# A change to a kernel

A Trainium2 kernel in raw Bass. Each change is traced through the code before it is run; then its result is given, and at the end why.

## The kernel

This version passes the check below. Parts that the changes do not touch are left out, as marked.

~~~python
from contextlib import ExitStack
import concourse.bass as bass
from concourse import mybir
F32 = mybir.dt.float32
F32R = mybir.dt.float32r
I32 = mybir.dt.int32
ALU = mybir.AluOpType
ACT = mybir.ActivationFunctionType
AX = mybir.AxisListType.X
ds = bass.ds
P = 128
BANK = 512
B, T, D = 4, 256, 512
NC = 1601
DC = D // P
TT = T // P
# ... lines 17 to 19 left out
H1, KV1, HD1 = 16, 4, 96
S1 = float(HD1) ** -0.5
G = 4
NG = H0 // G
GC = G * T
QT = GC // P
R, NE = 32, 8
WK = KV1 * HD1
WV = WK + HD0
L1 = T
NK = T + NC
# ... lines 31 to 37 left out
class Chain:
    def __init__(self, engine, sem, per, b=0):
        self.engine, self.sem, self.n = engine, sem, 0
        self.base = b * per + ONE if per else 0
    def mark(self, ins):
        self.n += 1
        ins.then_inc(self.sem, 1)
# ... lines 45 to 47 left out
def layernorm(dve, chain, out, x, st, mv, v, t, u, y, pause=lambda: None, between=lambda: None):
# ... lines 49 to 53 left out
    chain.mark(dve.tensor_scalar(v[:, 0:1], mv[:, 0, 1:2], EPS, None, ALU.add))
    chain.link(dve.bn_aggr(mv[:, 1, :], st[:, 1, :]))
    chain.link(dve.tensor_scalar(v[:, 1:2], mv[:, 1, 1:2], EPS, None, ALU.add))
    chain.link(dve.tensor_scalar(t[:, :].bitcast(I32), v[:, :].bitcast(I32), 1, None, ALU.logical_shift_right))
    chain.link(dve.tensor_scalar(y[:, :].bitcast(I32), t[:, :].bitcast(I32), -1.0, RSQRT_GUESS, ALU.mult, ALU.add))
    for _ in range(3):
        pause()
        chain.link(dve.tensor_tensor(t[:, :], y[:, :], y[:, :], ALU.mult))
        chain.link(dve.scalar_tensor_tensor(u[:, :], t[:, :], -0.5, v[:, :], ALU.mult, ALU.mult))
        chain.link(dve.scalar_tensor_tensor(y[:, :], u[:, :], 1.5, y[:, :], ALU.add, ALU.mult))
    last = None
    for i in range(TT):
        between()
        last = dve.tensor_scalar(out[:, i, :], x[:, i, :], mv[:, i, 0:1], y[:, i:i + 1], ALU.subtract, ALU.mult)
# ... lines 68 to 71 left out
def shift_rows(dve, rows, turned, negid):
    return dve.tensor_tensor(rows.rearrange("p (j m) -> p j m", j=QT),
                             turned.rearrange("p (o m) -> p o m", o=1).broadcast_to([QT, QT, P]),
                             negid[:, :].rearrange("p (j o) -> p j o", o=1).broadcast_to([QT, QT, P]), ALU.mult)
def build(nc, A, out):
    q_scr = nc.dram_tensor("q_scr", (B, 2, H1 * HD1, T), F32, kind="Internal").ap()
    k_scr = nc.dram_tensor("k_scr", (B, 2, KV1 * HD1, NK), F32, kind="Internal").ap()
    v_scr = nc.dram_tensor("v_scr", (B, 2, P, KT1, WK), F32, kind="Internal").ap()
# ... lines 80 to 86 stand in the diff
        ident = sb("ident", [P, P])
        negid = sb("negid", [QT, QT])
        ps = ctx.enter_context(nc.psum_tensor("ps", [P, 8 * BANK], F32))
        ln = {n: sb(f"ln_{n}", s) for n, s in
              (("st", [P, TT, 6]), ("mv", [P, TT, 2]), ("v", [P, TT]), ("t", [P, TT]), ("u", [P, TT]), ("y", [P, TT]))}
        w1T = sb("w1T", [P, DC, D])
        home = [sb(f"home{i}", [P, n], F32R) for i, n in enumerate((NK + 1, 2 * GC, NK + 1))]
        with ExitStack() as early:
            def weight(name, cols, dt=F32R):
                return early.enter_context(nc.sbuf_tensor(name, [P, DC, cols], dt))
            wkvh, wkvl = weight("wkvh", WV + WK), weight("wkvl", WV + WK)
            wqh, wql = weight("wqh", H1 * HD1), weight("wql", H1 * HD1)
            w0T = weight("w0T", D, F32)
            small = {n: early.enter_context(nc.sbuf_tensor(n, shape, F32)) for n, shape in
                     (("bias0", [P, D]), ("wqd", [P, DC, LQ]), ("wqk", [LQ, H0, 3 * HD0]), ("wvu", [P, NG * 2, 2, HD0 + 1]),
                      ("cq", [LQ, T]))}
            context_products(nc, A, ident, negid, ps, ln, home, wkvh, wkvl, wqh, wql, w0T, w1T, *small.values(),
# ... lines 104 to 110 stand in the diff
    TILES = [3, 3, 3, 4]
    NP = len(SIZES)
    N = B * NP
    KB = WK // P
    NW = 4
    F_Q, F_0, F_1, F_O, F_END = 6, 18, 22, 26, 42
    XW = SIZES[-1] + 1
    C0 = 3 * HD0
    with ExitStack() as ctx:
        def sb(name, shape, dt=F32):
            return ctx.enter_context(nc.sbuf_tensor(name, shape, dt))
        def sem(name):
            return ctx.enter_context(nc.semaphore(name))
        cnat = sb("cnat", [P, 3, 3, D])
        ctail = sb("ctail", [P, D])
        xa = sb("xa", [P, TT, D])
        xh, xl = [[home[i][:, 0:DC * XW].rearrange("p (c m) -> p c m", c=DC), sb(name, [P, DC, XW], F32R)]
                  for i, name in ((1, "xh"), (2, "xl"))]
        kst = [home[0][:, 0:4 * XW].rearrange("p (j r m) -> p j r m", j=2, r=2)[:, j] for j in range(2)] +             [sb("kst", [P, 2, XW], F32R)]
# ... lines 130 to 132 left out
        wrow = sb("wrow", [P, NW, D])
        wd = sb("wd", [P, DC, HD0])
        w0i = sb("w0i", [P, DC, D], I32)
        w0s = sb("w0s", [P, DC, D // P])
        w0z = sb("w0z", [P, DC, D // P])
# ... lines 138 to 158 left out
        def groups(n):
# ... lines 160 to 166 left out
            order = [("k", n, 0), ("c", n - 1), ("k", n, 1), ("k", n, 2)]
# ... lines 168 to 174 left out
        def last_reader(g):
            kind = g[0]
# ... lines 177 to 179 left out
        at, count = {}, {"act": 0, "dve": 0}
# ... lines 181 to 184 left out
        order = list(at)
# ... lines 186 to 189 left out
        def read(g):
            return done[last_reader(g)], at[g][1]
# ... lines 192 to 202 left out
        def _(sp):
            def load_w(w):
# ... lines 205 to 215 left out
                else:
                    r, kv = divmod(w - F_O, KV1)
# ... lines 218 to 232 left out
            def store_c(n):
                b, p = divmod(n, NP)
                sp.wait_ge(*read(("c", n)))
# ... lines 236 to 242 left out
            def load_small(n):
                if n == 1:
                    sp.dma_start(w0i[:, :, :], A["L0_ffn_weight_q"].rearrange("(a p) i -> p a i", p=P)).then_inc(w_0, 16)
                    sp.dma_start(w0s[:, :, :], A["L0_ffn_scale"].rearrange("(a p) i -> p a i", p=P)).then_inc(w_0, 16)
                    sp.dma_start(w0z[:, :, :], A["L0_ffn_zero_point"].rearrange("(a p) i -> p a i", p=P)).then_inc(w_0, 16)
                elif n == 2:
                    sp.dma_start(xa[:, :, :], A["x"][0].rearrange("(t p) d -> p t d", p=P)).then_inc(xa_in, 16)
                    sp.dma_start(wqd[:, :, :], A["L0_xattn_Wq_d"].rearrange("(c p) n -> p c n", p=P)).then_inc(w_small, 16)
                    sp.dma_start(bias0[:, :], A["L0_ffn_bias"].rearrange("(a n) -> a n", a=1).to_broadcast([P, D]))\
                        .then_inc(w_small, 16)
                elif n == 3:
                    for r in range(3):
                        sp.dma_start(wqk[:, :, r * HD0:(r + 1) * HD0],
                                     A["L0_xattn_W_qk"].rearrange("l (h e) -> l h e", e=HD0)).then_inc(w_small, 16)
# ... lines 257 to 267 left out
            for n in range(N):
# ... lines 269 to 272 left out
                for j in range(KB):
                    r0 = L1 + p * 3 * P
                    sp.wait_ge(*read(("k", n, j)))
                    sp.dma_start(k_scr[b, :, j * P:(j + 1) * P, r0:r0 + SIZES[p]].rearrange("r p m -> p r m"),
# ... lines 277 to 280 left out
                    load_w(w)
                for t in range(TILES[p]):
                    sp.wait_ge(*read(("v", n, t)))
                    for w in weights_of(n)[t:t + 1]:
                        if w >= F_O:
# ... lines 286 to 292 stand in the diff
                sp.dma_start(v_scr[b, :, :, k0:k0 + 3, :].rearrange("r p k e -> p r (k e)"),
                             vst[:, :, 0:3, :].bitcast(F32).rearrange("p r k e -> p r (k e)")).then_inc(v_st, 16)
                if TILES[p] == 4:
                    m = rows_in(n, 3)
                    sp.dma_start(v_scr[b, :, 0:m, KT1 - 1, :].rearrange("r p e -> p r e"), vst[0:m, :, 3, :].bitcast(F32))\
# ... lines 298 to 307 left out
        def _(pool):
            ready = Chain(pool, const, 0)
            ready.link(pool.memset(ident[:, :], 0.0))
            ready.link(pool.affine_select(out=ident[:, :], in_=ident[:, :], compare_op=ALU.not_equal, fill=1.0,
# ... lines 312 to 317 left out
            ready.link(pool.memset(negid[:, :], 0.0))
# ... lines 319 to 321 left out
        def _(pe):
            def open_bank(g):
                n = at[g][0]
                if n >= 4:
                    pe.wait_ge(*read(order[n - 4]))
                return bank_of(g)
            def turn(n):
# ... lines 329 to 331 left out
                pe.wait_ge(ctx_in[s], 16 * sum(1 + (TILES[m % NP] == 4) for m in range(s, n + 1, 3)))
# ... lines 333 to 351 left out
            def keys_of(n, j):
                out = open_bank(("k", n, j))
                if n == 0:
                    pe.wait_ge(*read(("w", j)))
# ... lines 356 to 366 left out
            def values_of(n, t):
                out = open_bank(("v", n, t))
                if n == 0 and t == 0:
                    pe.wait_ge(*read(("w", F_Q - 1)))
# ... lines 371 to 378 left out
            def turn_c(n):
                out = open_bank(("c", n))
                for t in range(TILES[n % NP]):
                    pe.wait_ge(*read(("v", n, t)))
# ... lines 383 to 394 left out
            def latent_queries():
                out = open_bank(("cq",))
                pe.wait_ge(*read(("x", 1)))
# ... lines 398 to 421 left out
        def _(act):
            act.dma_start(wd[:, :, :], A["L0_xattn_Wkv_d"].rearrange("(c p) n -> p c n", p=P)).then_inc(w_d, 16)
            def piece_hi(n):
# ... lines 425 to 427 left out
                for half in range(2):
                    act.wait_ge(tp, DC * n + 2 * half + 2)
                    src = ps[:, 2 * half * BANK:(2 * half + 2) * BANK].rearrange("p (c m) -> p c m", c=2)
                    act.copy(xh[n % 2][:, 2 * half:2 * half + 2, 0:k], src[:, :, 0:k]).then_inc(xh_done, 1)
            def weight(w):
                src = bank_of(("w", w)).rearrange("p (c m) -> p c m", c=DC)
                if w < F_0:
# ... lines 435 to 437 left out
                    act.copy(dst, src).then_inc(w_hi, 1)
                elif w < F_1:
                    act.wait_ge(*turned(("w", w)))
                    act.copy(w0T[:, :, (w - F_0) * P:(w - F_0 + 1) * P], src).then_inc(done["act"], 1)
                elif w >= F_O:
# ... lines 443 to 445 left out
                    act.copy(wo_out[:, w % 2, 0, :], bank_of(("w", w))[0:HD1, :]).then_inc(w_hi, 1)
            def keys_hi(n, j):
# ... lines 448 to 450 left out
                act.copy(kst[j][:, 0, 0:SIZES[n % NP]], bank_of(("k", n, j))[:, 0:SIZES[n % NP]]).then_inc(k_hi, 1)
            def values_hi(n, t):
# ... lines 453 to 456 left out
                act.copy(vst[0:m, 0, t, :], bank_of(("v", n, t))[0:m, HD0:WV]).then_inc(v_hi, 1)
            def c_copy(n):
# ... lines 459 to 461 left out
                act.copy(cs[:, 0:SIZES[n % NP]], bank_of(("c", n))[0:C0, 0:SIZES[n % NP]]).then_inc(c_hi, 1)
            for n in range(N + 1):
                for g in groups(n):
                    if g[0] == "w":
                        weight(g[1])
                        if g[1] == 0:
                            piece_hi(0)
                            act.wait_ge(w_d, 16)
                            act.copy(wkvh[:, :, WK:WK + HD0], wd[:, :, :]).then_inc(wd_hi, 1)
# ... lines 471 to 480 left out
                    elif g[0] == "cq":
                        act.wait_ge(*turned(g))
                        act.copy(cq[:, :], bank_of(g)[0:LQ, 0:T]).then_inc(done["act"], 1)
# ... lines 484 to 486 left out
        def _(dve):
# ... lines 488 to 502 left out
            def weight(w):
                src = bank_of(("w", w)).rearrange("p (c m) -> p c m", c=DC)
                if w < F_0:
# ... lines 506 to 510 left out
                    dve.tensor_tensor(lo, src, hi, ALU.subtract).then_inc(done["dve"], 1)
                elif F_1 <= w < F_O:
                    dve.wait_ge(*turned(("w", w)))
                    dve.tensor_copy(w1T[:, :, (w - F_1) * P:(w - F_1 + 1) * P], src).then_inc(done["dve"], 1)
                elif w >= F_O:
                    dve.wait_ge(w_hi, F_0 + w - F_O + 1)
                    dve.tensor_tensor(wo_out[:, w % 2, 1, :], bank_of(("w", w))[0:HD1, :], wo_out[:, w % 2, 0, :],
                                      ALU.subtract).then_inc(done["dve"], 1)
# ... lines 519 to 537 left out
            def group(n, g):
                if g[0] == "w":
                    weight(g[1])
                    if g[1] == 0:
                        piece_lo(0)
                        dve.wait_ge(wd_hi, 1)
                        dve.tensor_tensor(wkvl[:, :, WK:WK + HD0], wd[:, :, :], wkvh[:, :, WK:WK + HD0],
                                          ALU.subtract).then_inc(wd_lo, 1)
# ... lines 546 to 563 left out
def latent_attention_and_ffn(nc, A, ident, negid, ps, ln, home, wkvh, wkvl, wqh, wql, w0T, bias0, wqd, wqk, wvu, cq,
                             cst_scr, cv_scr, q_scr, k_scr, v_scr, x_scr):
    S = B * NG
# ... lines 567 to 571 left out
    NI = QT * len(cuts)
# ... lines 573 to 575 left out
    NQ, NKL = H1 * HD1 // T, -(-WK // T)
# ... lines 577 to 579 left out
    with ExitStack() as ctx:
        def sb(name, shape, dt=F32):
            return ctx.enter_context(nc.sbuf_tensor(name, shape, dt))
        def sem(name):
            return ctx.enter_context(nc.semaphore(name))
# ... lines 585 to 616 left out
        def maxima(s, first, end):
# ... lines 618 to 686 left out
        at, order, count = {}, [], {"act": 0, "dve": 0}
# ... lines 688 to 695 left out
        def read(g):
            return (row_done, g[1] + 1) if g[0] == "row" else (done[last_reader(g)], at[g][1])
# ... lines 698 to 702 left out
        def _(sp):
# ... lines 704 to 710 left out
            def load_rows(b, dst, sem):
                sp.dma_start(dst, A["x"][b].rearrange("(t p) d -> p t d", p=P)).then_inc(sem, 16)
            def store_x(e):
                sp.wait_ge(xn_done, 2 * e + 2)
                sp.dma_start(x_scr[e], x[:, e % 2, :, :].rearrange("p a d -> p (a d)")).then_inc(x1_st, 16)
            def store_qkv(e):
                for u in range(NU):
                    sp.wait_ge(*read(("q", e, u)))
# ... lines 719 to 729 left out
            def load_first_group():
                sp.wait_ge(s_mm, (B - 1) * NG * KT)
                for part, (dst, k) in enumerate(((home[0], k0_in), (home[2], k0_in))):
                    sp.dma_start(dst[0:HD1, 0:NK].bitcast(F32), k_scr[0, part, 0:HD1, :]).then_inc(k[part], 16)
                    sp.dma_start(home[1][0:HD1, part * GC:(part + 1) * GC].bitcast(F32).rearrange("d (g t) -> d g t", g=G),
                                 q_scr[0, part, 0:G * HD1, :].rearrange("(g d) t -> d g t", g=G)).then_inc(q0_in[part], 16)
# ... lines 736 to 770 left out
        def _(pe):
# ... lines 772 to 803 left out
            def latents(out, e, u):
                if u == 0:
                    pe.wait_ge(*read(("xt", e, 1, 1)))
                if u < NQ + NKL:
                    wh, wl, m0 = (wqh, wql, u * T) if u < NQ else (wkvh, wkvl, (u - NQ) * T)
# ... lines 809 to 822 left out
            def ring_item(g):
                n, out = at[g][0], bank_of(g)
                if n >= RB:
                    pe.wait_ge(*read(order[n - RB]))
                if g[0] == "max":
# ... lines 828 to 830 left out
                    if i == 0 and s < S:
                        pe.wait_ge(*read(("a", b, 2 * grp + 1)))
# ... lines 833 to 858 left out
                elif g[0] == "cq":
                    pe.wait_ge(*read(("xat", g[1], 1)))
                    for c in range(DC):
                        mm = pe.matmul(out[0:LQ, 0:T], wqd[:, c, :], xaT[:, c, :], start=(c == 0), stop=(c == DC - 1))
                elif g[0] == "a":
                    if g[1] and g[2] == 0:
                        pe.wait_ge(*read(("cq", g[1])))
# ... lines 866 to 871 left out
                elif g[0] == "ffn":
                    if g[2] == 0:
                        pe.wait_ge(*read(("xt", g[1], 0, 0)))
                        pe.wait_ge(*read(("xt", g[1], 0, 1)))
# ... lines 876 to 894 left out
        def _(act):
# ... lines 896 to 903 left out
            def copy_o(s):
# ... lines 905 to 907 left out
                act.copy(osb[:, :], bank(OB)).then_inc(o_done, 1)
            def ring_item(g):
# ... lines 910 to 913 left out
                if g[0] == "xat":
                    act.copy(xaT[:, 2 * g[2]:2 * g[2] + 2, :], src.rearrange("p (c m) -> p c m", c=2)).then_inc(done["act"], 1)
                elif g[0] == "cq":
                    act.copy(cq[:, :], src[0:LQ, 0:T]).then_inc(done["act"], 1)
                elif g[0] == "a":
                    act.copy(ast[0:HD1, g[2] * BANK:(g[2] + 1) * BANK], src[0:HD1, :]).then_inc(ahi, 1)
                elif g[0] == "xt":
                    dst = (xth if g[2] else xT)[:, 2 * g[3]:2 * g[3] + 2, :]
                    act.copy(dst, src.rearrange("p (c m) -> p c m", c=2)).then_inc(xth_done if g[2] else done["act"], 1)
                else:
# ... lines 924 to 926 left out
                    act.copy(qst[:, u % 2, 0, 0:width(u)].bitcast(F32R), src[:, 0:width(u)]).then_inc(qhi, 1)
# ... lines 928 to 941 left out
        def _(dve):
# ... lines 943 to 955 left out
            def attended(s, src):
# ... lines 957 to 968 left out
                dve.wait_ge(*read(("raise", s)))
                dve.wait_ge(step_f, chain.n)
                for t in range(TT):
                    xs = x[:, b % 2, t, g * P:(g + 1) * P].rearrange("p (h c e) -> p c h e", h=2, c=2)
# ... lines 973 to 975 left out
            def ring_item(g):
# ... lines 977 to 979 left out
                if g[0] == "max":
# ... lines 981 to 987 left out
                    if i == NI - 1:
                        dve.wait_ge(*read(g))
# ... lines 990 to 992 left out
                elif g[0] == "row":
# ... lines 994 to 997 left out
                    shift_rows(dve, rows, src[0:QT, 0:P], negid).then_inc(row_done, 1)
# ... lines 999 to 1006 left out
                elif g[0] == "a":
                    lo = ast[2 * HD0:3 * HD0, g[2] * BANK:(g[2] + 1) * BANK]
                    dve.wait_ge(ahi, 8 * g[1] + g[2] + 1)
                    dve.tensor_tensor(lo, src[2 * HD0:3 * HD0, :], lo, ALU.subtract).then_inc(done["dve"], 1)
                elif g[0] == "xt":
                    cols = slice(2 * g[3], 2 * g[3] + 2)
                    if g[2] == 0:
                        dve.wait_ge(*turned(g))
                        dve.tensor_copy(xT[:, cols, :], src.rearrange("p (c m) -> p c m", c=2)).then_inc(done["dve"], 1)
                    else:
                        dve.wait_ge(xth_done, 2 * g[1] + g[3] + 1)
                        dve.tensor_tensor(xtl[:, cols, :], src.rearrange("p (c m) -> p c m", c=2), xth[:, cols, :],
                                          ALU.subtract).then_inc(done["dve"], 1)
                elif g[0] == "ffn":
                    _, e, t = g
                    xs = x[:, e % 2, t, :]
                    dve.wait_ge(*turned(g))
                    dve.tensor_tensor(xs, src, xs, ALU.add).then_inc(done["dve"], 1)
                    dve.wait_ge(*read(g))
                    chain.link(dve.tensor_tensor(xs, xs, bias0[:, :], ALU.add))
                    if t == TT - 1:
                        normalise(e, 1)
                else:
                    _, e, u = g
                    n = width(u)
                    dve.wait_ge(qhi, NU * e + u + 1)
                    dve.tensor_tensor(qst[:, u % 2, 1, 0:n].bitcast(F32R), src[:, 0:n], qst[:, u % 2, 0, 0:n], ALU.subtract)\
# ... lines 1034 to 1046 stand in the diff
        def sem(name):
            return ctx.enter_context(nc.semaphore(name))
        kh = [home[0][0:HD1 + QT, :]] + [sb(f"kh{i}", [HD1 + QT, NK + 1], F32R) for i in (1, 2)]
        kl = [home[2][0:HD1, :], sb("kl1", [HD1, NK + 1], F32R)]
        vh = sb("vh", [P, 2, KT, HD1 + 1], F32R)
# ... lines 1052 to 1058 stand in the diff
        xT = sb("xT1", [P, DC, T])
        x = sb("x1", [P, B, TT, D])
        xn = sb("xn1", [P, TT, D])
        o = sb("o1", [P, GC])
        oh = sb("o1h", [HD1, GC], F32R)
        ol = sb("o1l", [HD1, GC], F32R)
        rec = sb("rec1", [P, G * TT])
        pm = sb("pm1", [P, QT, len(cuts)])
        mx = sb("mx1", [P, QT])
# ... lines 1068 to 1070 left out
        z = sb("z", [R, B, T])
        h8all = sb("h8all", [P, B, NE])
        dlall = sb("dlall", [P, B, NE])
        zp = sb("zp", [R + 1, B, T])
        li = sb("li", [NE, R])
        bm = sb("bm", [R + 1, D])
# ... lines 1077 to 1084 left out
        top = sb("top", [P, B, NE])
        wt = sb("wt", [P, B, NE])
        r4 = sb("r4", [P, B])
        wT = sb("wT", [NE, B * P])
        sums = sb("sums", [QT, P])
        w_small, const = sem("w_small1"), sem("const1")
# ... lines 1091 to 1097 stand in the diff
        av_mm, o_done, n_done = sem("values1"), sem("o_copied1"), sem("x_normal")
        oh_done, ol_done = sem("o_hi"), sem("o_lo")
        step, w_mix, mix_ones = sem("dve_step1"), sem("w_mixture"), sem("mixture_ones")
        to_exp, from_exp, to_pe, from_pe = sem("exp_asked"), sem("exp_given"), sem("pe_asked"), sem("pe_given")
        bm_done, zp_done, d_mm, y_done, o_st = sem("bm_scaled"), sem("zp_ready"), sem("delta_product"), sem("y_ready"), \
            sem("out_stored")
        block = ctx.enter_context(nc.Block())
        OB, M0, RB, SB = 3, 5, 3, 3
        def bank(i, n=BANK):
            return ps[:, i * BANK:i * BANK + n]
        def beside(s):
# ... lines 1109 to 1122 stand in the diff
        def delta_bank(n):
            return bank(4 + n % 4 if n < (B - 1) * TT else n % TT)
# ... lines 1125 to 1131 stand in the diff
        def loads(s, slots):
            return 16 * (s // slots + (s % slots > 0))
        @block.sync
        def _(sp):
            def load_k(s, part):
                b, kv = divmod(s, KV1)
                dst, sem = ((kh[s % 3], kh_in[s % 3]), (kl[s % 2], kl_in[s % 2]))[part]
                sp.dma_start(dst[0:HD1, 0:NK].bitcast(F32), k_scr[b, part, kv * HD1:(kv + 1) * HD1, :]).then_inc(sem, 16)
            def load_q(s, part):
                b, kv = divmod(s, KV1)
                dst, sem = ((qh[s % 3], qh_in[s % 3]), (ql[s % 2], ql_in[s % 2]))[part]
                src = q_scr[b, part, kv * G * HD1:(kv + 1) * G * HD1, :].rearrange("(g d) t -> d g t", g=G)
                sp.dma_start(dst[0:HD1, :].bitcast(F32).rearrange("d (g t) -> d g t", g=G), src).then_inc(sem, 16)
            def load_v(s, t0, t1, sem):
                b, kv = divmod(s, KV1)
                cols = slice(kv * HD1, (kv + 1) * HD1)
                for part, v in ((0, vh), (1, vl)):
                    sp.dma_start(v[:, s % 2, t0:t1, 0:HD1].bitcast(F32), v_scr[b, part, :, t0:t1, cols]).then_inc(sem, 16)
            def load_values(s):
                b, kv = divmod(s, KV1)
                load_v(s, FIRST if s == 0 else 0, KT - 1, v_in[s % 2])
                for part, v in ((0, vh), (1, vl)):
                    sp.dma_start(v[0:keys[-1], s % 2, KT - 1, 0:HD1].bitcast(F32),
# ... lines 1155 to 1162 stand in the diff
            load_values(0)
            load_k(1, 0)
            load_q(1, 0)
            load_wo(0)
            load_x(0)
            load_k(1, 1)
            load_q(1, 1)
# ... lines 1170 to 1177 stand in the diff
                sp.wait_ge(s_mm, (s + 1) * KT * 2)
                if s + 3 < S:
                    load_k(s + 3, 0)
                    load_q(s + 3, 0)
                if s + 2 < S:
                    load_k(s + 2, 1)
# ... lines 1184 to 1192 left out
        def _(pool):
# ... lines 1194 to 1199 left out
            for n in range(S * KT):
                m = keys[n % KT]
                for half in range(2):
                    cols = slice(half * BANK, (half + 1) * BANK)
                    pool.wait_ge(exp_done, 2 * n + half + 1)
                    pool.tensor_tensor(pl[0:m, n % 2, cols], pf[0:m, half, :], ph[0:m, n % 2, cols].bitcast(F32),
                                       ALU.subtract).then_inc(plo, 1)
        @block.tensor
        def _(pe):
            def ring_item(kind, a, i):
                n = ring[kind, a, i]
                at = bank(M0 + n % RB)
                if n >= RB:
                    pe.wait_ge(ring_done, n - RB + 1)
                if kind == "max":
# ... lines 1215 to 1219 left out
                    j, ch = i // len(cuts), i % len(cuts)
                    k0, _, k = cuts[ch]
                    mm = pe.matmul(at[:, 0:k], qh[a % 3][0:HD1, j * P:(j + 1) * P], kh[a % 3][0:HD1, k0:k0 + k],
                                   start=True, stop=True)
                elif kind == "sum":
                    pe.wait_ge(sum_in, (a + 1) * 16)
# ... lines 1226 to 1238 stand in the diff
                    for c in range(2):
                        for t in range(TT):
                            mm = pe.transpose(at[:, c * T + t * P:c * T + (t + 1) * P],
                                              xn[:, t, (2 * i + c) * P:(2 * i + c + 1) * P], ident[:, :])
                elif kind == "h":
                    if i == 0:
                        pe.wait_ge(*read("turn", a, 1))
                    for c in range(DC):
                        mm = pe.matmul(at, xT[:, c, i * P:(i + 1) * P], w1T[:, c, :], start=(c == 0), stop=(c == DC - 1))
                elif kind == "z":
                    if a == B - 1:
                        pe.wait_ge(*read("turn", a, 1))
                    for c in range(DC):
                        mm = pe.matmul(at[0:R, 0:T], aw[:, c, :], xT[:, c, :], start=(c == 0), stop=(c == DC - 1))
                elif kind == "h8":
                    for c in range(DC):
                        mm = pe.matmul(at[:, 0:NE], xT[:, c, 1:T:2], w1T[:, c, 0:NE], start=(c == 0), stop=(c == DC - 1))
                else:
                    pe.wait_ge(*read("z", a, 0))
                    mm = pe.matmul(at[:, 0:NE], z[:, a, 1:T:2], liT[:, :], start=True, stop=True)
                mm.then_inc(ring_mm, 1)
            def max_rows(s):
                pe.wait_ge(mxr_done, s)
                pe.transpose(bank(M0)[0:QT, 0:P], mx[:, :], ident[:, :]).then_inc(row_mm, 1)
            def scores(s, kt, fill):
# ... lines 1264 to 1269 left out
                for half in range(2):
# ... lines 1271 to 1273 left out
                    cols = slice(half * BANK, (half + 1) * BANK)
# ... lines 1275 to 1280 left out
            def values(s, kt, fill):
# ... lines 1282 to 1290 left out
                for half in range(2):
                    out, cols = bank(OB + half)[0:HD1 + 1, :], slice(half * BANK, (half + 1) * BANK)
                    pe.wait_ge(phi, 2 * n + half + 1)
                    pe.matmul(out, vh[0:m, s % 2, kt, :], ph[0:m, n % 2, cols], start=(kt == 0), stop=False)
                    pe.matmul(out, vl[0:m, s % 2, kt, :], ph[0:m, n % 2, cols], start=False, stop=False)
                    pe.wait_ge(plo, 2 * n + half + 1)
                    mm = pe.matmul(out, vh[0:m, s % 2, kt, :], pl[0:m, n % 2, cols], start=False, stop=(kt == KT - 1))
                    if half == 0:
                        fill()
                mm.then_inc(av_mm, 1)
            for s in range(S):
                if s == 1:
                    pe.wait_ge(w_small, 48)
# ... lines 1304 to 1310 stand in the diff
                for kt in range(KT):
                    if kt + 1 < KT:
                        scores(s, kt + 1, fill)
                        fill()
                    elif s + 1 < S:
                        scores(s + 1, 0, lambda: None)
                    if s + 1 < S and kt == KT - 2:
# ... lines 1318 to 1323 left out
            for item in beside(S) + last_batch():
                ring_item(*item)
            pe.wait_ge(exp_done, 2 * S * KT)
            pe.wait_ge(o_done, 2 * S)
            pe.wait_ge(mix_ones, 2)
            pe.wait_ge(to_pe, 1)
            pe.matmul(bank(2)[0:2, 0:P], pmx[:, :], ident[:, :], start=True, stop=True).then_inc(from_pe, 1)
            pe.wait_ge(to_pe, 2)
            pe.matmul(bank(3)[:, 0:2], ones2[:, :], dg[:, :], start=True, stop=True).then_inc(from_pe, 1)
            for t in range(TT):
                for c in range(DC):
                    pe.matmul(bank(t), xT[:, c, t * P:(t + 1) * P], w1T[:, c, :], start=(c == 0), stop=False)
# ... lines 1336 to 1352 left out
        def _(act):
            act.dma_start(aw[:, :, :], A["L1_ffn_A"].rearrange("(c p) r -> p c r", p=P)).then_inc(w_small, 16)
            with nc.allow_non_contiguous_dma(reason="256 values"):
                act.dma_start(liT[:, :], A["L1_ffn_LiMEs"].rearrange("e r -> r e")).then_inc(w_small, 16)
            act.dma_start(bias8[:, :], A["L1_ffn_b"][0:NE].rearrange("(a n) -> a n", a=1).to_broadcast([P, NE]))\
                .then_inc(w_small, 16)
            act.dma_start(bm[0:R, :], A["L1_ffn_Bmat"]).then_inc(w_mix, 16)
            act.dma_start(bm[R:R + 1, :], A["L1_ffn_b"].rearrange("(a n) -> a n", a=1)).then_inc(w_mix, 16)
            act.dma_start(li[:, :], A["L1_ffn_LiMEs"]).then_inc(w_mix, 16)
            def probs(s, kt):
# ... lines 1363 to 1365 left out
                for half in range(2):
                    src = bank((2 * n + half) % SB)[0:keys[kt], :]
                    cols = slice(half * BANK, (half + 1) * BANK)
                    act.wait_ge(s_mm, 2 * n + half + 1)
                    act.activation(ph[0:keys[kt], n % 2, cols], src, ACT.Exp, scale=S1).then_inc(phi, 1)
                    if 2 * n + half >= 2:
                        act.wait_ge(plo, 2 * n + half - 1)
                    act.activation(pf[0:keys[kt], half, :], src, ACT.Exp, scale=S1).then_inc(exp_done, 1)
# ... lines 1374 to 1395 stand in the diff
            act.activation(wt[:, :, :], lg[:, :, :], ACT.Exp, scale=-2.0).then_inc(from_exp, 1)
        @block.vector
        def _(dve):
            def max_all(s):
                dve.wait_ge(*read("max", s, NI - 1))
                if s > 1:
                    dve.wait_ge(row_mm, s - 1)
                dve.reduce_max(mx[:, :], pm[:, :, :], AX).then_inc(mxr_done, 1)
            def rows_of(s):
                dve.wait_ge(row_mm, s)
                shift_rows(dve, qh[s % 3][HD1:HD1 + QT, :], bank(M0)[0:QT, 0:P], negid).then_inc(row_done, 1)
            def ring_item(kind, a, i):
# ... lines 1408 to 1422 stand in the diff
                    j, ch = i // len(cuts), i % len(cuts)
                    ins = dve.reduce_max(pm[:, j, ch:ch + 1], at[:, 0:cuts[ch][1]], AX)
                elif kind == "sum":
                    ins = dve.reciprocal(rec[:, :], at[:, 0:QT])
# ... lines 1427 to 1432 stand in the diff
                    ins = dve.tensor_tensor(x[:, a, i, :], at, x[:, a, i, :], ALU.add)
                elif kind == "z":
                    ins = dve.tensor_copy(z[:, a, :], at[0:R, 0:T])
                elif kind == "h8":
                    ins = dve.tensor_tensor(h8all[:, a, :], at[:, 0:NE], bias8[:, :], ALU.add)
                else:
                    ins = dve.tensor_copy(dlall[:, a, :], at[:, 0:NE])
# ... lines 1440 to 1448 stand in the diff
            dve.wait_ge(w_small, 48)
            dve.wait_ge(w_mix, 48)
            dve.tensor_scalar(bm[0:R, :], bm[0:R, :], 16.0 / R, None, ALU.mult).then_inc(bm_done, 1)
            for s in range(S):
                items = iter(beside(s))
# ... lines 1454 to 1460 stand in the diff
                for kt in range(KT):
                    late = kt > KT - 4
                    if kt + 1 < KT:
                        fill(2)
                    if not late:
                        fill(2)
                    if s + 1 < S and kt == KT - 3:
                        max_all(s + 1)
                        rows_of(s + 1)
            for item in beside(S):
                ring_item(*item)
            normalise(B - 1, lambda: None)
            for item in last_batch():
                ring_item(*item)
            link = chain.link
            flat = "p b e -> p (b e)"
            dve.wait_ge(ring_done, len(ring))
            for i, rows in enumerate((h8all, dlall)):
                sf = rows[:, :, :].rearrange(flat)
                link(dve.scalar_tensor_tensor(ab[:, i, :], sf, -1.0, sf, ALU.mult, ALU.max))
# ... lines 1481 to 1484 left out
            link(dve.reciprocal(sc[:, 2:3], sc[:, 1:2]))
            dve.tensor_scalar(dg[:, :], ident[0:2, 0:2], sc[:, 2:3], 0.5, ALU.mult, ALU.mult).then_inc(to_pe, 1)
            dve.wait_ge(from_pe, 2)
            link(dve.tensor_copy(scl[:, :], bank(3)[:, 0:2]))
            link(dve.tensor_scalar(pb[:, :, :], dlall[:, :, :], scl[:, 1:2], None, ALU.mult))
            link(dve.scalar_tensor_tensor(lg[:, :, :], h8all[:, :, :], scl[:, 0:1], pb[:, :, :], ALU.mult, ALU.add))
# ... lines 1491 to 1493 left out
            dve.tensor_tensor(lg[:, :, :], lg[:, :, :], over(r4[:, :]), ALU.subtract).then_inc(to_exp, 1)
# ... lines 1495 to 1509 left out
            dve.tensor_tensor(wt[:, :, :], wt[:, :, :], over(r4[:, :]), ALU.mult).then_inc(to_pe, 1)
# ... lines 1511 to 1513 left out
            for b in range(B):
                dve.tensor_tensor(zp[0:R, b, :].rearrange("r (a n) -> r a n", n=2),
                                  z[:, b, :].rearrange("r (a n) -> r a n", n=2),
                                  bank(3)[0:R, b * P:(b + 1) * P].rearrange("r (a o) -> r a o", o=1).broadcast_to([R, P, 2]),
                                  ALU.mult).then_inc(zp_done, 1)
            for n in range(B * TT):
                b, t = divmod(n, TT)
                dve.wait_ge(d_mm, n + 1)
                dve.tensor_tensor(x[:, b, t, :], delta_bank(n), x[:, b, t, :], ALU.add).then_inc(y_done, 1)
# ... lines 1523 to 1540 left out
~~~

## The check

Each version is built for the chip and then run in the instruction-level simulator with its race detector on. The run must end, and the outputs must be finite and agree with the reference within bounds. A version can fail by a data race, a semaphore race, a deadlock, NaN or inf, wrong values, a read of memory that it has not written, or a refusal by the build. The simulator fills memory that was never written with NaN and refuses most reads of bytes that still belong to an earlier tile. The race detector takes semaphore waits and drains, with what follows from them, as order. Queue order serves between TensorE's matmuls and transposes, except in the row-tile case below; on another engine it does not order a compute instruction's write after an earlier compute instruction's read, whatever the distance. It also counts as data races, when nothing orders them, two engines on one PSUM bank and 32-partition quadrant, reads included; two matmuls from different row tiles of one tiling mode into one bank and quadrant; and two Pool instructions in which different Q7 cores both read or both write the same 16 partitions, the cores being counted from each operand's start partition. A wait on an engine's compute instruction covers its earlier compute instructions. Most reads of SBUF or PSUM bytes last written under another tensor's name are refused, padding included.

## Change 1, to the kernel above

~~~diff
--- before.py
+++ after.py
@@ -80,7 +80,9 @@
     cst_scr = nc.dram_tensor("cst_scr", (B, HD1, NC), F32, kind="Internal").ap()
     cv_scr = nc.dram_tensor("cv_scr", (B, P, KT0, HD0), F32, kind="Internal").ap()
     x_scr = nc.dram_tensor("x_scr", (B, P, TT * D), F32, kind="Internal").ap()
-    wo_scr = nc.dram_tensor("wo_turned", (H1 // G, 2, HD1, G, D), F32, kind="Internal").ap()
+    wo_scr = nc.dram_tensor("wo_turned", (H1 // G, 2, G, HD1, D), F32, kind="Internal").ap()
+    sum_scr = nc.dram_tensor("sum_scr", (1, GC), F32, kind="Internal").ap()
+    o_scr = nc.dram_tensor("o_scr", (G, HD1, T), F32, kind="Internal").ap()
     with ExitStack() as ctx:
         def sb(name, shape, dt=F32):
             return ctx.enter_context(nc.sbuf_tensor(name, shape, dt))
@@ -104,7 +106,7 @@
                              k_scr, v_scr, cst_scr, cv_scr, wo_scr)
             latent_attention_and_ffn(nc, A, ident, negid, ps, ln, home, wkvh, wkvl, wqh, wql, w0T, *small.values(),
                                      cst_scr, cv_scr, q_scr, k_scr, v_scr, x_scr)
-        grouped_attention(nc, A, ident, negid, ps, ln, home, q_scr, k_scr, v_scr, x_scr, wo_scr, w1T, out)
+        grouped_attention(nc, A, ident, negid, ps, ln, home, q_scr, k_scr, v_scr, x_scr, wo_scr, sum_scr, o_scr, w1T, out)
 def context_products(nc, A, ident, negid, ps, ln, home, wkvh, wkvl, wqh, wql, w0T, w1T, bias0, wqd, wqk, wvu, cq,
                      k_scr, v_scr, cst_scr, cv_scr, wo_scr):
     SIZES = [3 * P, 3 * P, 3 * P, NC - 9 * P]
@@ -286,7 +288,7 @@
                             r, kv = divmod(w - F_O, KV1)
                             sp.wait_ge(*read(("w", w)))
                             for part in range(2):
-                                sp.dma_start(wo_scr[kv, part, :, :, r * P:(r + 1) * P],
+                                sp.dma_start(wo_scr[kv, part, :, :, r * P:(r + 1) * P].rearrange("h d m -> d h m"),
                                              wo_out[:, w % 2, part, :].bitcast(F32).rearrange("d (h m) -> d h m", h=G))\
                                     .then_inc(o_st[w % 2], 16)
                 k0 = L1 // P + 3 * p
@@ -1034,13 +1036,17 @@
                         .then_inc(done["dve"], 1)
             for g in to_read:
                 ring_item(g)
-def grouped_attention(nc, A, ident, negid, ps, ln, home, q_scr, k_scr, v_scr, x_scr, wo_scr, w1T, out):
+def grouped_attention(nc, A, ident, negid, ps, ln, home, q_scr, k_scr, v_scr, x_scr, wo_scr, sum_scr, o_scr, w1T, out):
     S = B * KV1
     KT = KT1
     keys = [P] * (KT - 1) + [NK - (KT - 1) * P]
     cuts = widths(NK, 4)
     NI = QT * len(cuts)
     FIRST = 4
+    OC = G * HD1 // P
+    OW = D // 2
+    NO = TT * D // OW
+    OWN = ("invert", "normal", "low")
     with ExitStack() as ctx:
         def sb(name, shape, dt=F32):
             return ctx.enter_context(nc.sbuf_tensor(name, shape, dt))
@@ -1052,7 +1058,13 @@
         vl = sb("vl", [P, 2, KT, HD1 + 1], F32R)
         qh = [home[1][0:HD1 + QT, 0:GC]] + [sb(f"qh{i}", [HD1 + QT, GC], F32R) for i in (1, 2)]
         ql = [home[1][0:HD1, GC:2 * GC], sb("ql1", [HD1, GC], F32R)]
-        woT = sb("woT", [HD1, 2, G, D], F32R)
+        woT = sb("woT", [P, 2, OC, D], F32R)
+        woL = sb("wo_last", [HD1, 2, G, D], F32R)
+        recs = sb("sums_inverted", [QT, P])
+        orec = sb("o1_inverted", [HD1, GC])
+        os = sb("o1s", [P, OC, T])
+        osh = sb("o1sh", [P, OC, T], F32R)
+        osl = sb("o1sl", [P, OC, T], F32R)
         ph = sb("ph", [P, 2, GC], F32R)
         pl = sb("pl", [P, 2, GC], F32R)
         pf = sb("pf", [P, 2, BANK])
@@ -1091,7 +1103,10 @@
         kh_in, qh_in = [[sem(f"{n}_in{i}") for i in range(3)] for n in ("kh", "qh")]
         kl_in, ql_in, v_in = [[sem(f"{n}_in{i}") for i in range(2)] for n in ("kl", "ql", "v")]
         v0_in, x_in, ones = sem("v0_in"), sem("x1_in"), sem("key_ones")
-        wo_in, sum_in = sem("wo_in"), sem("sum_in")
+        wo_in, wol_in, sum_in = sem("wo_in"), sem("wo_last_in"), sem("sum_in")
+        rec_done, rec_out, rec_in = sem("sums_inverted"), sem("inverted_sent"), sem("inverted_spread")
+        o_out, os_in = sem("o_sent"), sem("o_stacked")
+        on_done, osh_done, osl_done = sem("o_normal"), sem("o_stacked_hi"), sem("o_stacked_lo")
         ring_mm, ring_done, mxr_done = sem("ring_product"), sem("ring_read"), sem("max_ready1")
         row_mm, row_done = sem("max_turned1"), sem("max_row1")
         s_mm, phi, exp_done, plo = sem("scores1"), sem("probs_hi"), sem("probs1"), sem("probs_lo")
@@ -1109,14 +1124,18 @@
             maxima = [("max", s + 1, i) for i in range(NI)] if s + 1 < S else []
             if s == 0:
                 return [None] * 12 + maxima
+            if s == S:
+                return [("sum", s - 1, 0)] + [("out", s - 1, i) for i in range(TT * G)]
             e = (s - 1) // KV1 - 1 if s % KV1 == 1 else -1
-            later = [[], [], [], [("turn", e, 0), ("turn", e, 1)], [], [("h", e, 0)], [("h", e, 1)], [("z", e, 0), ("h8", e, 0)]] \
-                if e >= 0 else [[]] * (TT * G)
-            order, maxima = (maxima[:12] if s < S - 1 else [None] * 12 * (s < S)) + [("sum", s - 1, 0)], maxima[12:]
-            for i in range(TT * G):
-                order += maxima[:2] + [("out", s - 1, i)] + later[i]
-                maxima = maxima[2:]
-            return order + maxima + ([("dl", e, 0)] if e >= 0 else [])
+            later = [("turn", e, 0), ("turn", e, 1), ("h", e, 0), ("h", e, 1), ("z", e, 0), ("h8", e, 0), ("dl", e, 0)] \
+                if e >= 0 else [None] * 7
+            most = maxima or [None] * NI
+            own = [(kind, s - 1, 0) for kind in ("invert", "normal", "low")]
+            order = most[:6] + own[:1] + most[6:14] + later[:2] + own[1:2] + most[14:19] + later[2:3] + most[19:23] + later[3:4] + most[23:26] + later[4:6] + \
+                most[26:28] + later[6:] + [None, None] + own[2:] + [None]
+            for i in range(NO):
+                order += [("stacked", s - 1, i), most[28 + i]]
+            return order
         def last_batch():
             e = B - 1
             return [("turn", e, 0), ("turn", e, 1), ("z", e, 0), ("h8", e, 0), ("dl", e, 0)]
@@ -1125,7 +1144,7 @@
         ring = {}
         for s in range(S + 1):
             for item in beside(s) + (last_batch() if s == S else []):
-                if item:
+                if item and item[0] not in OWN:
                     ring[item] = len(ring)
         def read(kind, a, i):
             return ring_done, ring[kind, a, i] + 1
@@ -1155,8 +1174,11 @@
                                  v_scr[b, part, 0:keys[-1], KT - 1, kv * HD1:(kv + 1) * HD1]).then_inc(v_in[s % 2], 16)
             def load_wo(s):
                 if s:
-                    sp.wait_ge(ring_mm, ring["out", s - 1, TT * G - 1] + 1)
-                sp.dma_start(woT[:, :, :, :].bitcast(F32), wo_scr[s % KV1].rearrange("r d h m -> d r h m")).then_inc(wo_in, 16)
+                    sp.wait_ge(ring_mm, ring["stacked", s - 1, NO - 1] + 1)
+                for part in range(2):
+                    sp.dma_start(woT[:, part, :, :].bitcast(F32),
+                                 wo_scr[s % KV1, part].rearrange("h d m -> (h d) m").rearrange("(c p) m -> p c m", p=P))\
+                        .then_inc(wo_in, 16)
             def load_x(b):
                 sp.dma_start(x[:, b, :, :].rearrange("p a d -> p (a d)"), x_scr[b]).then_inc(x_in, 16)
             load_v(0, 0, FIRST, v0_in)
@@ -1170,8 +1192,11 @@
             load_values(1)
             load_k(2, 0)
             load_q(2, 0)
+            for part in range(2):
+                sp.dma_start(woL[:, part, :, :].bitcast(F32), wo_scr[KV1 - 1, part].rearrange("h d m -> d h m"))\
+                    .then_inc(wol_in, 16)
             for s in range(S):
-                if 0 < s:
+                if 0 < s < S - 1:
                     load_wo(s)
                 if s % KV1 == 2 and s // KV1 + 1 < B:
                     load_x(s // KV1 + 1)
@@ -1226,13 +1251,25 @@
                     mm = pe.matmul(at[:, 0:QT], sums[:, :], ident[0:QT, 0:QT], start=True, stop=True)
                 elif kind == "out":
                     if i == 0:
-                        pe.wait_ge(wo_in, 16 * (a + 1))
-                        pe.wait_ge(ol_done, a + 1)
+                        pe.wait_ge(wol_in, 32)
+                        pe.wait_ge(ol_done, 1)
                     h, t = i // TT, i % TT
                     cols = slice(h * T + t * P, h * T + (t + 1) * P)
-                    pe.matmul(at, oh[:, cols], woT[:, 0, h, :], start=True, stop=False)
-                    pe.matmul(at, oh[:, cols], woT[:, 1, h, :], start=False, stop=False)
-                    mm = pe.matmul(at, ol[:, cols], woT[:, 0, h, :], start=False, stop=True)
+                    pe.matmul(at, oh[:, cols], woL[:, 0, h, :], start=True, stop=False)
+                    pe.matmul(at, oh[:, cols], woL[:, 1, h, :], start=False, stop=False)
+                    mm = pe.matmul(at, ol[:, cols], woL[:, 0, h, :], start=False, stop=True)
+                elif kind == "stacked":
+                    if i == 0:
+                        pe.wait_ge(wo_in, 32 * (a + 1))
+                        pe.wait_ge(osh_done, a + 1)
+                        pe.wait_ge(osl_done, a + 1)
+                    t, m0 = i // (D // OW), i % (D // OW) * OW
+                    n_mm = 0
+                    for left, part in ((osh, 0), (osh, 1), (osl, 0)):
+                        for c in range(OC):
+                            mm = pe.matmul(at[:, 0:OW], left[:, c, t * P:(t + 1) * P], woT[:, part, c, m0:m0 + OW],
+                                           start=(n_mm == 0), stop=(n_mm == 3 * OC - 1))
+                            n_mm += 1
                 elif kind == "turn":
                     if i == 0:
                         pe.wait_ge(n_done, a + 1)
@@ -1304,7 +1341,7 @@
                 items = iter(beside(s))
                 def fill():
                     item = next(items, None)
-                    if item:
+                    if item and item[0] not in OWN:
                         ring_item(*item)
                 if s == 0:
                     scores(0, 0, lambda: None)
@@ -1374,22 +1411,43 @@
             def send_sums(s):
                 act.wait_ge(o_done, 2 * s + 2)
                 act.dma_start(sums[:, :], o[HD1:HD1 + 1, :].rearrange("o (j m) -> o j m", j=QT)).then_inc(sum_in, 16)
-                act.copy(oh[:, :], o[0:HD1, :]).then_inc(oh_done, 1)
+            def send_parts(s):
+                act.wait_ge(rec_done, s + 1)
+                act.dma_start(sum_scr[0].rearrange("(j m) -> j m", j=QT), recs[:, :]).then_inc(rec_out, 16)
+            def spread_parts(s):
+                act.wait_ge(rec_out, 16 * (s + 1))
+                act.dma_start(orec[:, :], sum_scr.to_broadcast([HD1, GC])).then_inc(rec_in, 16)
+            def send_o(s):
+                act.wait_ge(on_done, s + 1)
+                act.dma_start(o_scr.rearrange("g d t -> d g t"), o[0:HD1, :].rearrange("d (g t) -> d g t", g=G))\
+                    .then_inc(o_out, 16)
+            def stack_o(s):
+                act.wait_ge(o_out, 16 * (s + 1))
+                act.dma_start(os[:, :, :], o_scr.rearrange("g d t -> (g d) t").rearrange("(c p) t -> p c t", p=P))\
+                    .then_inc(os_in, 16)
+            def stacked_hi(s):
+                act.wait_ge(os_in, 16 * (s + 1))
+                if s:
+                    act.wait_ge(ring_mm, ring["stacked", s - 1, NO - 1] + 1)
+                act.copy(osh[:, :, :], os[:, :, :]).then_inc(osh_done, 1)
             probs(0, 0)
             for s in range(S):
                 for kt in range(KT):
                     if kt:
                         probs(s, kt)
-                    if kt == 1 and s:
-                        send_sums(s - 1)
+                    if s:
+                        step = {2: send_parts, 3: spread_parts, 6: send_o, 7: stack_o, 9: stacked_hi}.get(kt)
+                        if step:
+                            step(s - 1)
                 if s + 1 < S:
                     probs(s + 1, 0)
                 act.wait_ge(av_mm, (s + 1) * KT)
                 if s:
-                    act.wait_ge(ring_mm, ring["out", s - 1, TT * G - 1] + 1)
+                    act.wait_ge(o_out, 16 * s)
                 for half in range(2):
                     act.copy(o[0:HD1 + 1, half * BANK:(half + 1) * BANK], bank(OB + half)[0:HD1 + 1, :]).then_inc(o_done, 1)
-            send_sums(S - 1)
+                send_sums(s)
+            act.copy(oh[:, :], o[0:HD1, :]).then_inc(oh_done, 1)
             act.wait_ge(to_exp, 1)
             act.activation(pb[:, :, :], lg[:, :, :], ACT.Exp).then_inc(from_exp, 1)
             act.wait_ge(to_exp, 2)
@@ -1408,15 +1466,16 @@
                 n = ring[kind, a, i]
                 at = bank(M0 + n % RB)
                 if kind == "sum":
-                    dve.wait_ge(oh_done, a + 1)
+                    dve.wait_ge(oh_done, 1)
                     dve.tensor_tensor(ol[:, :], o[0:HD1, :], oh[:, :].bitcast(F32), ALU.subtract).then_inc(ol_done, 1)
                 if kind == "max" and i == 0 and a > 1:
                     dve.wait_ge(mxr_done, a - 1)
-                if kind == "sum" and a:
-                    dve.wait_ge(*read("out", a - 1, TT * G - 1))
                 if kind == "out":
                     dve.wait_ge(*(read("out", a, i - TT) if i >= TT else read("sum", a, 0)))
-                    if i == 0:
+                if kind == "stacked":
+                    if a % KV1:
+                        dve.wait_ge(*read("stacked", a - 1, i))
+                    elif i == 0:
                         dve.wait_ge(x_in, 16 * (a // KV1 + 1))
                 dve.wait_ge(ring_mm, n + 1)
                 if kind == "max":
@@ -1427,6 +1486,9 @@
                 elif kind == "out":
                     xs = x[:, a // KV1, i % TT, :]
                     ins = dve.scalar_tensor_tensor(xs, at, rec[:, i:i + 1], xs, ALU.mult, ALU.add)
+                elif kind == "stacked":
+                    xs = x[:, a // KV1, i // (D // OW), i % (D // OW) * OW:(i % (D // OW) + 1) * OW]
+                    ins = dve.tensor_tensor(xs, at[:, 0:OW], xs, ALU.add)
                 elif kind == "turn":
                     ins = dve.tensor_copy(xT[:, 2 * i:2 * i + 2, :], at.rearrange("p (c m) -> p c m", c=2))
                 elif kind == "h":
@@ -1440,9 +1502,18 @@
                 ins.then_inc(ring_done, 1)
             chain = Chain(dve, step, 0)
             def normalise(e, pause):
-                dve.wait_ge(*read("out", KV1 * e + KV1 - 1, TT * G - 1))
+                dve.wait_ge(*(read("stacked", KV1 * e + KV1 - 1, NO - 1) if e < B - 1 else read("out", S - 1, TT * G - 1)))
                 layernorm(dve, chain, xn, x[:, e, :, :], ln["st"], ln["mv"], ln["v"], ln["t"], ln["u"],
                           ln["y"], pause, pause).then_inc(n_done, 1)
+            def invert(s):
+                dve.wait_ge(sum_in, 16 * (s + 1))
+                dve.reciprocal(recs[:, :], sums[:, :]).then_inc(rec_done, 1)
+            def normal_o(s):
+                dve.wait_ge(rec_in, 16 * (s + 1))
+                dve.tensor_tensor(o[0:HD1, :], o[0:HD1, :], orec[:, :], ALU.mult).then_inc(on_done, 1)
+            def stacked_lo(s):
+                dve.wait_ge(osh_done, s + 1)
+                dve.tensor_tensor(osl[:, :, :], os[:, :, :], osh[:, :, :].bitcast(F32), ALU.subtract).then_inc(osl_done, 1)
             for i in (1, 2):
                 dve.memset(kh[i][HD1:HD1 + QT, :].bitcast(F32), 1.0).then_inc(ones, 1)
                 dve.memset(kh[i][0:HD1, NK:NK + 1].bitcast(F32), 0.0).then_inc(ones, 1)
@@ -1454,7 +1525,9 @@
                 def fill(n):
                     for _ in range(n):
                         item = next(items, None)
-                        if item:
+                        if item and item[0] in OWN:
+                            {"invert": invert, "normal": normal_o, "low": stacked_lo}[item[0]](s - 1)
+                        elif item:
                             ring_item(*item)
                 if s % KV1 == 1 and s > 1:
                     normalise((s - 1) // KV1 - 1, lambda: fill(1))
~~~

### Trace

1. Hunks in order.
- DRAM: `wo_scr` becomes (4, 2, G, HD1, D); `sum_scr` (1, 1024) and `o_scr` (4, 96, 256) are new.
- Signature and call: two more arguments.
- Phase-one store into `wo_scr`: destination rearranged.
- Constants: OC = 4·96/128 = 3, OW = 256, NO = 4, and `OWN`.
- SBUF: `woT` [128, 2, 3, 512]; new `woL`, `recs`, `orec`, `os`, `osh`, `osl`.
- Semaphores: `wol_in`, `rec_*`, `o_out`, `os_in`, `on_done`, `osh_done`, `osl_done`.
- `beside`: new item order; `OWN` items stay out of `ring`.
- SP: `load_wo` in two DMAs, `woL` loaded once, loop guard `0 < s < S - 1`.
- PE: "out" only for the last step; new "stacked" kind.
- ACT: sums sent at once; five stages at kt 2, 3, 6, 7, 9.
- DVE: changed waits, "stacked" add, `normalise` wait, `invert`, `normal_o`, `stacked_lo`.

2. Layout. The store views (h, d, 128) as d h m, matching `wo_out` as d (h m). The load merges (h d) to 384 rows and splits them as c·128+p. `os` is filled from `o_scr` by the same (g d) to (c p) mapping, so both contraction sides agree. `o` columns are g·T+t, as `h * T + t * P` in "out" shows. Nine matmuls (three parts, three c) accumulate 256 fp32 columns, within one bank. The sum row is column j·128+m, and `recs[j, m]` lands there in `sum_scr`. The arithmetic holds.

3. Space. Net growth is 12288+16384−16384 for the weights, 512 for `recs`, 4096 for `orec` and 9216 for the stacks: 26112 bytes. Printed third-phase tensors: keys 22296, values 23280, queries 12288, weights 28672, new small ones 13824, probabilities 20480, `xT`/`x`/`xn` 24576, `o`/`oh`/`ol` 12288, `z`/`zp` 8192, `bm`/`wT` 4096, and roughly 1.5 KB of small ones. With about 32000 persistent bytes this is near 203500, against about 212992 usable on the Trainium skill's SBUF page. Some declarations are left out; those used in printed code (`aw`, `liT`, `lg` and so on) are small. Space is not the likely failure.

4. Item counts. For 0 < s < 16, 32 maxima slots, 7 later slots, 3 own, 3 None and 4 stacked give 49. Does DVE finish before `max_all` at kt = 12? kt 0 to 11 take 4 each, 48; kt 12 takes 2 more, 50. It fits by one. Indices: invert 6, normal 17, low 39, first stacked 41, last maximum 48. At s = 15 `most` is 32 Nones, so `most[28 + i]` is in range if NI = 32; four cuts follow from 1857 keys in banks of 512, though `widths` is not printed.

5. PE pace. The fill calls inside `scores` are left out. Step s = 0 has 44 slots; three per kt would leave some maxima unissued before the kt = 13 branch, so about four per kt is implied. Then about 50 slots pass by kt 12, covering 49. A faster pace would bring stacked earlier, which matters in the next step.

6. Can the new ACT waits form a cycle? Take s = 5.
- kt 2: `send_parts` waits `rec_done` 5. DVE index 6 needs six maxima from PE (kt 0 and 1) and `sum_in` 80, sent at the end of s = 4.
- kt 3: `spread_parts` waits the DMA.
- DVE index 17 waits `rec_in` 80, after turn items at 15 and 16. PE issues those around kt 3 and 4, needing probabilities no later than kt 4; ACT passes these before blocking at kt 6. `n_done` is given by `normalise`, whose visible pauses take 5 items, well short of turn.
- kt 6, 7, 9: `o_out`, `os_in`, then `osh_done`.
- DVE index 39 waits `osh_done`; PE meets index 41 around kt 10, by which time the scores and values ACT needs through kt 9 are issued.
At four slots per kt there is no cycle; the exact fills remain unseen.

7. Are the reused buffers ordered?
- `o`: ACT overwrites it at the end of s after `o_out` 16·s, covering `send_o(s-1)`. The sums DMA is covered through `sum_in`, `rec_done` and the kt 2 wait.
- `sums`: rewritten after `rec_done`, so `invert` has read it.
- `recs`: rewritten after the next `sum_in`, whose sender waited `rec_out`.
- `sum_scr` and `orec`: rewritten after the next `rec_done`. DVE gave it after an earlier `rec_in` wait and `normal_o`.
- `o_scr`: rewritten after ACT waited `os_in`.
- `os`: rewritten after the next `on_done`. DVE is past `stacked_lo`, which waited for the ACT copy through `osh_done`.
- `osh`: ACT waits the previous stacked `ring_mm`. PE had waited `osl_done`, so DVE's read is covered too.
- `osl`: DVE writes after waiting `ring_mm` for the previous stacked items.
Each reuse closes on a completion wait.

8. Weights. Every `load_wo` raises `wo_in` by 32, and "stacked" waits `32 * (a + 1)`. The next load waits the last stacked product, so no early increment from a later load fills the count. The DMA page asks for the full completion count, which this gives. Loads run for s = 0 to 14, matching stacked a = 0 to 14; no missing ring key is asked. `woL` waits 32 of 32.

9. x updates. A stacked item with a % 4 ≠ 0 waits the same slice of a−1; at a % 4 = 0, i = 0 waits the x load, and later items follow that wait on DVE. The final "out" waits the sum read, whose `ring_done` value also covers stacked 14. `normalise` at s = 5, 9, 13 reads stacked 3, 7, 11; the last reads "out" 15.

10. Last step. `send_sums(15)` makes `sum_in` 256, as PE's sum waits. `oh` is copied once, then DVE writes `ol` before waiting the sum product. `beside(16)` has no own item or None, so the unguarded loops are safe.

11. PSUM and names. RB = 3 gives banks 5 to 7, and PE waits the read three items back. The last ring item before `max_rows` is now maximum 31, so `max_all` covers every reader of bank 5. The local name `step` in the ACT function hides the semaphore only there; its printed use is on DVE. GpSimd gets no new operand, and no DMA touches PSUM.

12. Weighing. No fault appears in printed lines. The riskiest new access is PE's read of `osh` and `osl` in "stacked", closed by `pe.wait_ge(osl_done, a + 1)`. The residual danger is a hang should the unseen fills run much faster, then a hidden space total. The forecast is a pass.

Verdict before the run: it passes the check (chance of passing: 80 in 100).

### Result

The version passed the check. It also gave the right result on a Trainium2 chip.

## Why change 1 passed

A near version deadlocked:

~~~text
DeadlockException: Deadlock detected!
simulate(): machine quiescent with 63 timeline(s) still parked — deadlock:
  core 0 I-11097: parked on SemWait { wait: SyncWait { sync_type: semaphore, id: 195, ant_name: Some("ring_product"), wait_mode: sem_ge_imm, wait_value: Some(218), wait_reg: None }, receive_overhead_ns: 0 }
  core 0 I-11592: parked on SemWait { wait: SyncWait { sync_type: semaphore, id: 202, ant_name: Some("probs1"), wait_mode: sem_ge_imm, wait_value: Some(174), wait_reg: None }, receive_overhead_ns: 35 }
[cut]
~~~

From that version to this one:

~~~diff
--- before.py
+++ after.py
@@ -1047,4 +1047,5 @@
     OW = D // 2
     NO = TT * D // OW
+    OWN = ("invert", "normal", "low")
     with ExitStack() as ctx:
         def sb(name, shape, dt=F32):
@@ -1130,6 +1131,7 @@
                 if e >= 0 else [None] * 7
             most = maxima or [None] * NI
-            order = most[:14] + later[:2] + most[14:19] + later[2:3] + most[19:23] + later[3:4] + most[23:26] + later[4:6] + \
-                most[26:28] + later[6:] + [None] * 5
+            own = [(kind, s - 1, 0) for kind in ("invert", "normal", "low")]
+            order = most[:6] + own[:1] + most[6:14] + later[:2] + own[1:2] + most[14:19] + later[2:3] + most[19:23] + later[3:4] + most[23:26] + later[4:6] + \
+                most[26:28] + later[6:] + [None, None] + own[2:] + [None]
             for i in range(NO):
                 order += [("stacked", s - 1, i), most[28 + i]]
@@ -1143,5 +1145,5 @@
         for s in range(S + 1):
             for item in beside(s) + (last_batch() if s == S else []):
-                if item:
+                if item and item[0] not in OWN:
                     ring[item] = len(ring)
         def read(kind, a, i):
@@ -1340,5 +1342,5 @@
                 def fill():
                     item = next(items, None)
-                    if item:
+                    if item and item[0] not in OWN:
                         ring_item(*item)
                 if s == 0:
@@ -1524,5 +1526,7 @@
                     for _ in range(n):
                         item = next(items, None)
-                        if item:
+                        if item and item[0] in OWN:
+                            {"invert": invert, "normal": normal_o, "low": stacked_lo}[item[0]](s - 1)
+                        elif item:
                             ring_item(*item)
                 if s % KV1 == 1 and s > 1:
@@ -1534,10 +1538,4 @@
                     if not late:
                         fill(2)
-                    if s and kt == 0:
-                        invert(s - 1)
-                    if s and kt == 4:
-                        normal_o(s - 1)
-                    if s and kt == 8:
-                        stacked_lo(s - 1)
                     if s + 1 < S and kt == KT - 3:
                         max_all(s + 1)
~~~

The weak point is a cycle between DVE and PE. PE's first "stacked" product waits `pe.wait_ge(osl_done, a + 1)`. DVE raises that count only in `stacked_lo`, and DVE's own "stacked" item waits for PE's product through `dve.wait_ge(ring_mm, n + 1)`. DVE must therefore run `stacked_lo` first.

In this version `own[2:]` puts it at slot 39 and the first "stacked" at slot 41 of the same list, so no number of fills can swap them.

The near version ran it on `if s and kt == 8`, with "stacked" at slot 40. At s = 5, `normalise` first takes at least 5 items (3 pauses and 2 betweens in the printed lines). Nine trips of 4 follow before the call: at least 41 items, which cover slots 0 to 40. DVE thus met "stacked" before `stacked_lo`. Without `normalise`, 36 items precede the call, which is safe.

The message fits s = 5. There, the item `("stacked", 4, 3)` has ring index 32 + 4·36 + 41 = 217, so 218 is likely SP's `load_wo(5)` wait. The `probs1` wait for 174 is likely Pool's, with n = 86 = 5·15 + 11: kt 11 of s = 5. The message names neither engine, and the DVE and PE waits are not in the printed part. The rule comes from the code's waits and each engine's program order.

The trace in hindsight. The forecast was right. Step 6 decided it: it set "DVE index 39 waits `osh_done`" against PE meeting index 41, with 5 items taken by the visible pauses of `normalise`. Step 4's slots recount correctly: 49 items against 50 by kt 12. Steps 5 and 6 rested on the left-out fills in `scores`, step 3 on left-out declarations, and step 4 on unprinted `widths`. The result settles these doubts for this version: the space fits, the fills make no cycle, and the chip gave the right result.

To carry over. When a helper on one engine gives the semaphore that another engine's queued item waits for, check that it precedes the dependent item on its own engine on every path. Count items consumed early, such as those `normalise` takes through its pauses.
